# A change to a kernel

A Trainium2 kernel in raw Bass. Each change is traced through the code before it is run; then its result is given, and at the end why.

## The inputs

From the reference program:

~~~python
kernel_name = 'mk_adaln_d1_jaxref_r4_11f3d8'
~~~

The reference program's inputs, by name, type and shape:

~~~text
L0_attn_hidden_states: float32 [4, 1024, 512]
L0_attn_q_w: float32 [512, 512]
L0_attn_q_b: float32 [512]
L0_attn_k_w: float32 [32, 512]
L0_attn_k_b: float32 [32]
L0_attn_v_w: float32 [32, 512]
L0_attn_v_b: float32 [32]
L0_attn_o_w: float32 [512, 512]
L0_attn_o_b: float32 [512]
L0_ffn_SU_ug: float32 [512]
L0_ffn_SU_dp: float32 [2048]
L0_ffn_Wscale_ug: float32 [4096]
L0_ffn_Wscale_dp: float32 [512]
L0_ffn_W_up: float32 [2048, 512]
L0_ffn_W_gate: float32 [2048, 512]
L0_ffn_W_down: float32 [512, 2048]
L0_c: float32 [4, 512]
L0_wmod: float32 [512, 3072]
~~~

## The kernel

This version passes the check below. Parts that the changes do not touch are left out, as marked.

~~~python
import concourse.bass as bass
from concourse import mybir
from contextlib import ExitStack
F32 = mybir.dt.float32
F32R = mybir.dt.float32r
ALU = mybir.AluOpType
ACT = mybir.ActivationFunctionType
AX = mybir.AxisListType
P = 128
D = 512
KT = D // P
HEADS = 16
HD = D // HEADS
GROUPS = KT
FF = 2048
FT = FF // P
HALF = 512
SCALE = HD ** -0.5
EPS = 1e-5
BIG = 2.0 ** 100
UNITS = [
    [(0, 0, 512, 0)], [(1, 128, 384, 0), (3, 384, 128, 384)], [(2, 256, 256, 0), (6, 768, 256, 256)],
    [(0, 512, 512, 0)], [(1, 512, 512, 0)], [(2, 512, 512, 0)],
    [(3, 512, 512, 0)], [(4, 512, 512, 0)], [(5, 640, 384, 0), (7, 896, 128, 384)],
]
NU = len(UNITS)
PART_ENDS, PARTS_OF_HEAD = (4, 8), 2
TRIANGLES = {u: [col for kt, q0, _, col in parts if q0 == kt * P]
             for u, parts in enumerate(UNITS) if any(q0 == kt * P for kt, q0, _, _ in parts)}
BLOCKS_AT = {(kt, q0 // P + n): (u, col + n * P) for u, parts in enumerate(UNITS) for kt, q0, w, col in parts for n in range(w // P)}
PAIRS, FIRST_UNITS = 4, 3
SUMMED_UNITS = (4, 5, 6, 7)
PR_SLOTS = 2 * FIRST_UNITS + (NU - FIRST_UNITS) + 2
FIRST_PART_UNITS = 6
WEIGHED = [
    [(0, 0, (0, 4)), (1, 0, (1, 5)), (2, 0, (2, 6)), (3, 0, (3, 7)), (0, "sum", ((0, 3), (6, 7))), (1, "sum", ((0, 2), (6, 6))),
     (2, 1, (2, 6)), (3, 1, (3, 7)), (0, "sum", ((1, 3),)), (1, 1, (1, 5)), (2, 2, (2, 6)), (3, 2, (3, 7)), (0, 1, (4,)), (0, 2, (4,)),
     (1, 2, (5,)), (2, 6, (6,)), (3, 6, (7,))],
    [(0, 3, (4,)), (1, 3, (5,)), (2, 3, (6,)), (3, 3, (3, 7)), (0, 4, (4,)), (1, 4, (5,)), (2, 4, (6,)), (0, "sum", ((3, 3), (5, 7))),
     (1, 5, (5,)), (2, 5, (6,)), (3, 4, (7,)), (1, "sum", ((1, 2), (5, 6))), (2, "sum", ((0, 1), (5, 5))), (3, 5, (7,)),
     (0, "sum", ((2, 3), (7, 7))), (3, 7, (7,)), (1, "sum", ((2, 2), ("all", 6))), (2, "sum", ((1, 1), ("all", 5))),
     (3, "sum", ((0, 0), ("all", 4))), (0, "sum", (("all", 7),))],
]
SLOTS = [
    [(3, 0, 512, 0)], [(4, 0, 512, 0)], [(5, 0, 512, 0)], [(6, 0, 512, 0)], [(7, 0, 512, 0)], [(7, 512, 512, 0)],
    [(6, 512, 384, 0), (0, 0, 128, 384)], [(2, 0, 384, 0), (4, 512, 128, 384)], [(5, 512, 256, 0), (1, 0, 256, 256)],
]
NS = len(SLOTS)
FIRST_PART = {qt: i for i, parts in enumerate(SLOTS) for qt, k0, _, _ in parts if qt >= 4 and k0 == 0}
AHEAD = 2
STATS = {(1, 4): 0, (1, 8): 1, (2, 4): 2, (2, 8): 3, (3, 4): 4, (3, 8): 5, (4, 4): 6, (4, 8): 7}
ROOT_STEP = 5
NORM_ROWS = {(6, 1): 0, (6, 4): 1, (6, 7): 2, (7, 1): 3, (7, 4): 4, (7, 7): 5, (8, 2): 6, (8, 6): 7}
OUT_TILES = {5: {2: 0, 6: 1}, 6: {2: 2, 6: 3}, 7: {2: 4, 6: 5}, 8: {2: 6, 6: 7}}
BIAS_STEP, BIAS_UNIT = 4, 7
ROWS = {(9, 4): (0, 0), (9, 8): (0, 1), (10, 4): (0, 2), (10, 8): (0, 3), (11, 4): (1, 0), (11, 8): (1, 1), (12, 4): (1, 2), (12, 8): (1, 3)}
KV_STEP = 13
TOP_UNIT, FIRST_WEIGHED = 2, 6
STACK_UNITS = (3, 7)
FIRST_PARTS, LATER_PARTS = (0, 1), (2, 5, 3, 4)
PART_ROWS = 32
PART_BANKS = (2, 7)
# ... lines 63 to 74 stand in the diff
TAIL_TILES = {3: 0, 4: 1, 5: 2, 8: 3, 9: 4, 10: 5, 13: 6, 14: 7}
NT = HALF // P
UG_RING, D_RING = 3, 4
STORE_AFTER, LOAD_BEFORE, FIRST_LOADS = 1, 1, 4
PLAIN = 2
FIRST_HALVES = PLAIN * FT
ITEMS, TOKENS = 7, HALF // 2
UP_FIRST, UP_SECOND, UP_LAST, BOTH, SECONDS, ALL_GATE, GATE_FIRST = 0, 1, 3, 5, 4, 6, 2
BOTH_BANK, GATES_BANK = 2, 3
ADDED, BOTH_ADDED, GATES_ADDED, PART_ADDED, FIRST_ADDED, FIRST_MULTIPLIED = 5, 1, 2, 3, 4, 5
HALVES_RING = 3
INPUT_STEPS = {13: (0, 1, 3), 14: (4, 5, 6), 15: (2,)}
INPUT_SUMS = {2: 0, 4: 1, 5: 2, 6: 3}
SUMS_MADE = {4: 1, 5: 2, 6: 3, 2: 4}
def probs_slot(H, u):
    return H % 2 * FIRST_UNITS + u if u < FIRST_UNITS else FIRST_UNITS + u
def output_place(t):
    return (PAIRS - 1 - t % PAIRS) * 2 + t // PAIRS
def feature(g):
    return (g - 2) % FT if g >= FIRST_HALVES else g % FT
def side_work(H, heads):
    b, n = divmod(H, HEADS)
# ... lines 97 to 103 stand in the diff
        for i in range(NS):
            units[i].append(("max", H + AHEAD, i))
    if H == 0:
# ... lines 107 to 112 stand in the diff
        for u, t in OUT_TILES.get(n, {}).items():
            units[u].insert(0, ("out", b - 1, t))
    if H - n + HEADS < heads:
        for u in range(NU):
            if (n, u) in ROWS:
                ends[u].append(("rows", b + 1, *ROWS[n, u]))
        if n == KV_STEP:
            units[2].insert(0, ("kv", b + 1, 0))
            units[5].insert(0, ("kv", b + 1, 1))
            units[8].append(("v", b + 1))
    for kind in ("across", "along"):
        for i, (_, at, u) in enumerate(f for f in FOLDS if f[0] == kind):
            if at == left:
                ends[u].append((kind, i))
    for kind, where in (("turn", TURNS), ("had", HADS)):
        for k, (at, u) in enumerate(where):
            if at == left:
                ends[u].append((kind, k))
    return begin, units, ends
def side_before():
    order = [("rows", 0, 0, k) for k in range(KT)] + [("rows", 0, 1, 0), ("rows", 0, 1, 1), ("q", 0, 0)]
    order += [("rows", 0, 1, 2), ("rows", 0, 1, 3), ("kv", 0, 0), ("q", 0, 1), ("kv", 0, 1)]
    return order + [("max", 0, i) for i in range(NS)] + [("top", 0), ("v", 0)]
def side_places(B):
    order = side_before()
    for H in range(B * HEADS):
        begin, units, ends = side_work(H, B * HEADS)
        order += begin + [key for u in range(NU) for key in units[u] + ends[u]]
    return {key: place for place, key in enumerate(order)}
class Chain:
    def __init__(self, engine, sem):
        self.engine, self.sem, self.base, self.n = engine, sem, 0, 0
    def link(self, instruction):
        self.n += 1
        instruction.then_inc(self.sem, 1)
        self.engine.wait_ge(self.sem, self.base + self.n)
def program(nc, io, B, S):
    TT = S // P
    assert S == 2 * HALF and TT == 8 and B > 1
    x1_dram = nc.dram_tensor("x1_dram", (B, TT, P, D), F32).ap()
    gains_dram = nc.dram_tensor("gains_dram", (2, B, D), F32).ap()
    inverse_dram = nc.dram_tensor("inverse_sums_dram", (4, S), F32).ap()
    qw_dram = nc.dram_tensor("qw_split_dram", (GROUPS, P, 2, KT, P), F32).ap()
    across_dram = nc.dram_tensor("down_across_dram", (FF, D), F32).ap()
    down_dram = nc.dram_tensor("down_split_dram", (FF, 2, D), F32).ap()
    items_dram = nc.dram_tensor("upgate_items_dram", (FT, P, 2, ITEMS, 2 * P), F32).ap()
    dram = dict(x1=x1_dram, gains=gains_dram, inverse=inverse_dram, qw=qw_dram, across=across_dram, down=down_dram, items=items_dram)
    ctx = ExitStack()
    with ctx:
        def sem(name):
            return ctx.enter_context(nc.semaphore(name))
        def place(stack, name, shape, dt=F32):
            return stack.enter_context(nc.sbuf_tensor(name, shape, dt))
        banks = ctx.enter_context(nc.psum_tensor("banks", [P, 8, HALF], F32))
        K = dict(
            ident=place(ctx, "ident", [P, P]), had=place(ctx, "hadamard", [P, P], F32R),
            mod=place(ctx, "mod", [P, 4, KT, B]), eps=place(ctx, "eps", [P, 1]), scratch=place(ctx, "scratch", [P, 1]),
            su=place(ctx, "signs", [P, KT + FT]), sug=place(ctx, "scale_upgate", [P, 2, FT]),
        )
        with ExitStack() as s:
            A = dict(
                ht=place(s, "h_t_split", [P, 2, KT, S], F32R), x=place(s, "x", [P, TT, D]),
                kvw=place(s, "kvw_split", [P, 2, KT, P], F32R), kv=place(s, "kv", [P, S]),
                qs=place(s, "q_split", [P, 2, S], F32R), qw=place(s, "qw_group", [P, 2, KT, P], F32R),
                masked_scores=place(s, "masked_scores", [P, 2, HALF]), mask=place(s, "mask_row", [P, HALF]),
                pr=place(s, "probs", [P, PR_SLOTS, HALF]), qst=place(s, "q_stacks", [P, 4, S], F32R), og=place(s, "o_group", [P, 3, S]),
                kst=place(s, "k_stack", [P, 2, S], F32R), vs=place(s, "values", [P, 2, TT, HD]), oraw=place(s, "o_and_sums", [P, 2, HALF]),
                ot=place(s, "o_split", [P, 2, KT, S], F32R), ow=place(s, "ow_split", [P, 2, KT, D], F32R),
                x1xr=place(s, "x1_and_residual", [P, 4, D]), ga=place(s, "gain_row", [P, D]),
                ob=place(s, "output_bias", [P, D]), across=place(s, "across", [P, P]),
                kvb=place(s, "kvb", [P, 1]), qb=place(s, "qb_group", [P, 1]),
                m1=place(s, "max_all", [P, 8]), nm=place(s, "neg_max", [P, 2 * 8], F32R), mr=place(s, "neg_max_rows", [16, 2, P], F32R),
                sums=place(s, "sums", [P, S // HD]), ones=place(s, "ones", [P, HD]), st6=place(s, "ln_stats", [P, TT, 6]), mv=place(s, "ln_mean_var", [P, TT, 2]),
                rs=place(s, "ln_rstd", [P, 3, TT]),
            )
        with ExitStack() as s:
            place(s, "under_fold", [P, 2 * KT * S])
            W = dict(fold=place(s, "fold_split", [P, 2, 2, D], F32R))
            with ExitStack() as first:
                W["raw"] = place(first, "fold_raw", [P, FOLD_RING, D])
            W["again"] = place(s, "fold_again", [P, FOLD_RING, D])
            W["across"] = A["across"]
# ... lines 195 to 204 left out
        with ExitStack() as s:
            F = dict(
                x1=[place(s, "x1_in0", [P, NT, D])], xn=place(s, "x1_normed", [P, KT, HALF]),
# ... lines 208 to 211 left out
            F["wr"].append(place(s, "w_ring1", [P, 2, KT, 2, P], F32R))
# ... lines 213 to 215 left out
            F["st6"], F["mv"], F["rs"] = A["st6"][:, 0:NT, :], A["mv"][:, 0:NT, :], A["rs"][:, 0:2, 0:NT]
            place(s, "under_h2", [P, 2 * S + 4 * TT * HD - 3 * HALF])
            F["ht"].append(place(s, "h2_t_split1", [P, 2, KT, HALF], F32R))
            F["x1"].append(place(s, "x1_in1", [P, NT, D]))
            F["gbw"], F["out_sb"] = place(s, "gbw", [P, B, D]), place(s, "out_sb", [P, NT, D])
        with ExitStack() as s:
            place(s, "under_items", [P, 2 * NT * D + 2 * KT * HALF + 2 * KT * HALF + KT * HALF])
            N = dict(wq=[place(s, f"items_ring{n}", [P, 2, ITEMS, 2 * P], F32R) for n in range(2)])
            place(s, "under_items2", [P, 38 * HALF])
            N["wq"].append(place(s, "items_ring2", [P, 2, ITEMS, 2 * P], F32R))
# ... lines 226 to 256 left out
def phase(nc, io, dram, B, S, sem, banks, K, A, W, Z, F, N):
    TT = S // P
    ALL = B * HEADS
# ... lines 260 to 262 left out
    across_rows, down_rows, items_dram = dram["across"], dram["down"], dram["items"]
# ... lines 264 to 274 left out
    raw, fold, again, across = W["raw"], W["fold"], W["again"], W["across"]
# ... lines 276 to 352 left out
    def side_taken(engine, key):
        r, use = slot(key)
        engine.wait_ge(side_free[r], use)
# ... lines 356 to 359 left out
    with nc.Block() as block:
        @block.sync
        def _(sp):
# ... lines 363 to 371 left out
            def load_max(H):
                s = H % 4
                side_taken(sp, ("top", H))
# ... lines 375 to 395 left out
                sp.dma_start(xr[:, t % 2, :], io["x"][b, t]).then_inc(xr_in[t % 2], 16)
            def load_gains(b):
                if b:
                    sp.wait_ge(x1_ready, b * TT)
                else:
                    sp.wait_ge(gains_out, 32)
                sp.dma_start(ga[:], gains_dram[0, b:b + 1].to_broadcast([P, D])).then_inc(ga_in, 16)
                sp.dma_start(ob[:], io["ob"].to_broadcast([P, D])).then_inc(ob_in, 16)
            def store_tile(b, t):
                sp.wait_ge(x1_ready, b * TT + t + 1)
                sp.dma_start(x1_dram[b, t], x1[:, t % 2, :]).then_inc(x1_out[t % 2], 16)
                if t + 2 < TT:
                    load_residual(b, t + 2)
            def load_rows(b, t):
                for k in range(KT):
                    side_taken(sp, ("rows", b - 1, 1, k))
                sp.dma_start(x[:, t, :], io["x"][b, t]).then_inc(x_in[t], 16)
            def load_block(blk):
                b, h = divmod(blk, 2)
                if blk >= 2:
                    sp.wait_ge(out_ready, (blk - 1) * NT)
                if h == 0:
                    for n in range(2):
                        sp.wait_ge(x1_out[n], 16 * (b + 1) * TT // 2)
                sp.dma_start(fx1[h][:], x1_dram[b, h * NT:(h + 1) * NT].rearrange("t p n -> p t n")).then_inc(fx1_in, 16)
            def load_upgate(g):
                if g >= UG_RING:
                    sp.wait_ge(ug_ready, g - UG_RING + 1)
                if g - UG_RING >= FIRST_HALVES - FT:
                    sp.wait_ge(items_lo, g - UG_RING - (FIRST_HALVES - FT) + 1)
                    sp.wait_ge(weights_summed, g - UG_RING - (FIRST_HALVES - FT) + 1)
                sp.dma_start(ugr[g % UG_RING][:], io["w_ug"][g % FT]).then_inc(ug_in[g % UG_RING], 16)
            def load_items(n):
                if n == 2:
                    sp.wait_ge(ug_done, FIRST_HALVES)
                    for half in range(2):
                        sp.wait_ge(items_out[half], 16 * (FT // 2 - 1))
                if n == HALVES_RING + 1:
                    sp.wait_ge(items_out[0], 16 * FT // 2)
                    sp.wait_ge(products_made, ITEMS)
                if n == FT:
                    sp.wait_ge(items_out[1], 16 * FT // 2)
                if n >= HALVES_RING + 2:
                    sp.wait_ge(products_made, ITEMS * (n - HALVES_RING + 1))
                r = (n - 2) % HALVES_RING
                sp.dma_start(wq[r][:].bitcast(F32), items_dram[feature(FIRST_HALVES + n)]).then_inc(items_in[r], 16)
            def load_down(g):
                if g == 0:
                    sp.wait_ge(scored, ALL * NU)
                    for n in range(2):
                        sp.wait_ge(fold_out[n], 16 * FT)
                if g >= D_RING:
                    sp.wait_ge(d_done, g - D_RING + 1)
                sp.dma_start(dr[g % D_RING][:].bitcast(F32), down_rows[feature(g) * P:(feature(g) + 1) * P]).then_inc(d_in[g % D_RING], 16)
            def store_block(blk):
                b, h = divmod(blk, 2)
                for t in range(NT):
                    sp.wait_ge(out_ready, blk * NT + t + 1)
                    sp.dma_start(io["out"][b, h * NT + t], out_sb[:, t, :]).then_inc(stored, 16)
            def network(g):
                blk, f = divmod(g, FT)
                if g + UG_RING < FIRST_HALVES:
                    load_upgate(g + UG_RING)
                if 2 <= g + 2 < STEPS and g:
                    load_down(g + 2)
                if FIRST_HALVES + 2 <= g + HALVES_RING < STEPS:
                    load_items(g + HALVES_RING - FIRST_HALVES)
                if f == X_STEP:
                    if blk:
                        store_block(blk - 1)
                    if blk + 1 < BLOCKS:
                        load_block(blk + 1)
                if blk == 0 and f in TAIL_TILES:
                    store_tile(B - 1, TAIL_TILES[f])
                if g == FT - 1:
                    sp.wait_ge(x1_ready, B * TT)
                    sp.dma_start(gbw[:], gains_dram[1:2].to_broadcast([P, B, D])).then_inc(gbw_in, 16)
            def step(H):
                b, n = divmod(H, HEADS)
                begin, _, _ = side_work(H, ALL)
# ... lines 476 to 482 stand in the diff
                    load_max(H + 1)
                if begin and begin[0][1] + 1 < ALL // 4:
                    fetch_group(begin[0][1] + 1)
                if ALL - H == BLOCK_IN:
                    load_block(0)
                if H:
                    gather(H - 1)
                if H == FLOOR_STEP + 1:
                    sp.wait_ge(gains_ready, 1)
                    for gain in range(2):
# ... lines 493 to 498 stand in the diff
                    for t in OUT_TILES.get(n, {}).values():
                        store_tile(b - 1, t)
                if b == 0 and n < TT // 2 and B > 1:
                    for t in (2 * n, 2 * n + 1):
                        load_rows(1, t)
                if n >= KV_STEP and b + 2 < B:
                    for t in range(3 * (n - KV_STEP), min(TT, 3 * (n - KV_STEP) + 3)):
                        load_rows(b + 2, t)
                left = ALL - H
                if left == BLOCK_IN:
                    load_upgate(0)
                if left == AHEAD + 1:
                    for i in range(NS - SLOTS_SIDE, NS):
                        side_taken(sp, ("max", ALL - 1, i))
                    load_upgate(1)
            def begin():
                wmv = io["wmod"].rearrange("(k p) (m n) -> m p k n", p=P, n=D)
                wmk = io["wmod"].rearrange("(k p) (m n) -> k p m n", p=P, n=D)
                def load_part(m):
                    sp.dma_start(wm[m], wmv[m]).then_inc(wm_in[m], 16)
                sp.dma_start(ct, io["cT"]).then_inc(c_in, 16)
                for t in range(TT // 2):
                    sp.dma_start(x[:, t, :], io["x"][0, t]).then_inc(x_in[t], 16)
                for k in range(KT):
                    for m in FIRST_PARTS:
                        sp.dma_start(wm[m][:, k, :], wmk[k, :, m, :]).then_inc(wm_first_in[k], 16)
                for t in range(TT // 2, TT):
                    sp.dma_start(x[:, t, :], io["x"][0, t]).then_inc(x_in[t], 16)
                sp.dma_start(q_raw, io["qwT"].rearrange("(k p) n -> p k n", p=P)).then_inc(qw_raw_in, 16)
                for r in range(3):
                    sp.dma_start(kv_raw[:, :, r * HD:(r + 1) * HD], io["kwT"].rearrange("(k p) n -> p k n", p=P)).then_inc(kvw_in, 16)
                sp.dma_start(kv_raw[:, :, 96:P], io["vwT"].rearrange("(k p) n -> p k n", p=P)).then_inc(kvw_in, 16)
                sp.dma_start(qb[:], io["qb"][0]).then_inc(qw_in, 16)
                load_part(2)
                for r in range(3):
                    sp.dma_start(kvb[r * HD:(r + 1) * HD, :], io["kb"]).then_inc(kvb_in, 16)
                sp.dma_start(kvb[96:P, :], io["vb"]).then_inc(kvb_in, 16)
                load_part(5)
                sp.wait_ge(part_done, 1)
                load_part(3)
                load_part(4)
                for h in range(2):
                    side_taken(sp, ("q", 0, h))
                for H in range(3):
                    load_stack(H)
                sp.wait_ge(qw_split_ready, KT)
                for G in range(GROUPS):
                    sp.dma_start(qw_dram[G], q_split[:, :, :, G * P:(G + 1) * P].bitcast(F32)).then_inc(qw_out, 16)
                load_max(0)
                for to, of in ((had_raw, io["had"]), (su[:, 0:KT], io["su_ug"]), (su[:, KT:], io["su_dp"]), (sug[:], io["ws_ug"]),
                               (wsd, io["ws_dp"].to_broadcast([B, D]))):
                    sp.dma_start(to, of).then_inc(small_in, 16)
                sp.dma_start(ow_raw[:], io["owT"].rearrange("(k p) n -> p k n", p=P)).then_inc(ow_in, 16)
                sp.wait_ge(qw_out, 16 * GROUPS)
                fetch_group(1)
            begin()
            for H in range(ALL):
                step(H)
            gather(ALL - 1)
            sp.wait_ge(pv_done, ALL * PARTS_OF_HEAD)
            load_down(0)
            load_upgate(2)
            spread_inverses(ALL // 4 - 1)
            load_down(1)
            load_down(2)
            load_gains(B - 1)
            for t in range(2):
                load_residual(B - 1, t)
            for n in range(2):
                sp.wait_ge(gathered[n], 80 * ALL // 2)
            for g in range(STEPS):
                network(g)
            store_block(BLOCKS - 1)
            sp.wait_ge(stored, 16 * BLOCKS * NT)
            sp.wait_ge(qw_in, 32 * B * GROUPS - 16)
            sp.wait_ge(kvb_in, 64)
        @block.scalar
        def _(act):
            def modulate(key):
                _, b, h, k = key
# ... lines 579 to 609 left out
            def load_fold(kind, i):
                if kind == "across":
                    if i == 0:
                        act.dma_start(across[:], io["across"]).then_inc(across_in, 16)
# ... lines 614 to 619 left out
            def store_fold(key):
                kind, i = key
                side_taken(act, key)
                if kind == "across":
# ... lines 624 to 626 left out
            def fold_halves(key):
                kind, i = key
                use = (FT if kind == "along" else 0) + i
# ... lines 630 to 634 left out
                if kind == "across":
# ... lines 636 to 638 left out
            def fold_transfers(H, u):
                for kind in ("across", "along"):
                    for i, (_, left, at) in enumerate(f for f in FOLDS if f[0] == kind):
                        if (ALL - left) * NU + at + STORE_AFTER == H * NU + u:
                            store_fold((kind, i))
                        if kind == "across" and i < FOLD_RING and (ALL - H, u) == (FOLDS[0][1] + 1, FIRST_LOADS + i):
                            load_fold(kind, i)
                        if kind == "along" and i == 0 and (ALL - left) * NU == H * NU + u + LOAD_BEFORE:
# ... lines 647 to 765 left out
            def side_step(keys):
                for key in keys:
                    if key[0] == "rows":
                        modulate(key)
                    elif key[0] in ("across", "along"):
# ... lines 771 to 797 left out
            def step(H):
                b, n = divmod(H, HEADS)
                begin, units, ends = side_work(H, ALL)
# ... lines 801 to 803 left out
                if begin and H > 8:
                    for half in range(2):
                        round_group(H // 4 - 2, half)
                side_step(begin)
                for u in range(NU):
# ... lines 809 to 821 left out
                    side_step(units[u])
# ... lines 823 to 825 left out
                    if H % 4 == 1 and not begin and u in (6, 7):
                        round_group(H // 4 - 2, u - 6)
                    fold_transfers(H, u)
                    left = ALL - H
                    if left == CROSS_LEFT and u == 6:
                        round_crossed(0, range(KT))
                    if (left, u) == (CAST_LEFT, 2):
# ... lines 833 to 945 left out
        def _(dve):
            chain = Chain(dve, dve_step)
            def reduce_slot(key):
# ... lines 949 to 952 left out
                if i >= NS - 2:
                    side_taken(dve, ("max", H, i - 2))
                for qt, k0, w, col in SLOTS[i]:
                    out, part = m1[:, qt:qt + 1], side[:, r, col:col + w]
                    if k0 + w == (qt + 1) * P:
                        if k0:
                            side_taken(dve, ("max", H, FIRST_PART[qt]))
# ... lines 960 to 964 left out
            def negate_maxima(H):
                for i in range(NS - SLOTS_SIDE, NS):
                    side_taken(dve, ("max", H, i))
# ... lines 968 to 978 left out
            def split_rows(key):
                _, b, h, k = key
                i, at = h * KT + k, slice(h * HALF, (h + 1) * HALF)
                side_taken(dve, key)
                nc.vector.tensor_tensor(ht[:, 1, k, at], kv[:, i % 2 * HALF:(i % 2 + 1) * HALF], ht[:, 0, k, at].bitcast(F32),
                                        ALU.subtract).then_inc(ht_lo, 1)
            def stack_keys(b, h):
                at = slice(h * HALF, (h + 1) * HALF)
                side_taken(dve, ("kv", b, h))
# ... lines 988 to 1014 left out
            def project_rest(key):
                side_taken(dve, key)
# ... lines 1017 to 1023 left out
            def block_statistics(nb, t):
# ... lines 1025 to 1027 left out
                if t == NT - 1:
                    chain.link(last)
                    for n in range(NT):
# ... lines 1031 to 1035 left out
            def block_rows(nb, t):
                nc.vector.tensor_scalar(xn[:, t, :], fx1[nb % 2][:, t, :], F["mv"][:, t, 0:1], F["rs"][:, 1, t:t + 1],
                                        ALU.subtract, ALU.mult).then_inc(xn2_ready, 1)
            def cross(nb, stage):
                if stage == 0 and nb:
                    dve.wait_ge(h2_ready, nb * KT)
                elif stage == 0:
                    for k in range(KT):
                        side_taken(dve, ("turn", k))
# ... lines 1045 to 1149 left out
            def halves(g):
# ... lines 1151 to 1162 left out
                if f == 1:
                    for t in range(NT):
# ... lines 1165 to 1167 left out
            def around(g):
                blk, f = divmod(g, FT)
                nb = blk + 1
                if f == STATS_STEP:
                    for t in range(NT):
                        block_statistics(nb, t)
                if f == NORM_STEP:
                    block_inverses(nb)
                    for t in range(NT):
                        block_rows(nb, t)
# ... lines 1178 to 1184 left out
            def outputs(blk):
# ... lines 1186 to 1188 left out
                dve.wait_ge(stored, 16 * blk * NT)
                for t in range(NT):
                    if t < NT - 1:
                        dve.wait_ge(acc_done, blk * (NT - 1) + t + 1)
# ... lines 1193 to 1197 left out
                if blk < PLAIN - 1:
                    for t in range(NT):
                        residual(blk, t)
            def residual(blk, t):
                dve.wait_ge(acc_read, blk * NT + t + 1)
# ... lines 1203 to 1215 left out
                        scale_group(ALL // 4 - 2, half)
                    invert_sums(ALL // 4 - 1)
                if nb < PLAIN and f in HAD_STEPS:
                    for k in HAD_STEPS[f]:
                        had_rest(nb, k, free_bank(g, k)).then_inc(ht2_lo, 1)
                if blk == 0 and f in TAIL_TILES:
                    t = TAIL_TILES[f]
                    dve.wait_ge(projected, t + 1)
                    gained(B - 1, t, free_bank(g, 0)).then_inc(tail_read, 1)
                    dve.wait_ge(tail_read, t + 1)
                    with_residual(B - 1, t)
                weighted(g)
                if 0 <= made < FT:
                    rest_of_sums(made)
                if g == 1:
                    for half in range(2):
                        scale_group(ALL // 4 - 1, half)
                if g in (0, 2):
                    for half in range(2):
                        split_group(ALL // 4 - 2 + g // 2, half)
                if f == 0 and blk:
                    outputs(blk - 1)
                if ahead:
                    around(g)
            def side_step(keys):
                for key in keys:
                    if key[0] == "rows":
                        split_rows(key)
                    elif key[0] == "q":
                        split_queries(key)
                    elif key[0] == "out":
                        project_tile(key)
                    elif key[0] == "along":
                        fold_rest(key)
                    elif key[0] == "shifts":
                        shifts(key)
                    elif key[0] == "had":
                        had_rest(0, key[1], side[:, slot(key)[0], :]).then_inc(side_free[slot(key)[0]], 1)
                    elif key[0] == "max":
                        reduce_slot(key)
                        if key[2] == NS - 1:
                            negate_maxima(key[1])
            def step(H):
                b, n = divmod(H, HEADS)
                begin, units, ends = side_work(H, ALL)
                G = H // 4 - 1
                if H % 4 == 1 and H > 4:
                    if begin and G:
                        for half in range(2):
                            scale_group(G - 1, half)
                    invert_sums(G)
                    if begin and G:
                        for half in range(2):
                            split_group(G - 1, half)
                if H in PROJECTION_STEPS:
                    for k in range(2):
                        projection_weights(2 * PROJECTION_STEPS.index(H) + k)
                side_step(begin)
                for u in range(NU):
                    side_step(units[u])
                    side_step(ends[u])
                    if u in PART_ENDS:
                        for key in (key for before in units[u - 4:u + 1] for key in before if key[0] == "out"):
                            project_rest(key)
                    if n == KV_STEP and b + 1 < B and u in STACK_UNITS:
                        stack_keys(b + 1, STACK_UNITS.index(u))
                    prepare(H, u)
                    if H % 4 == 1 and not begin and u == PART_ENDS[0]:
                        for half in range(2):
                            scale_group(G - 1, half)
                    if H % 4 == 1 and not begin and u == PART_ENDS[1]:
                        for half in range(2):
                            split_group(G - 1, half)
                    if b + 1 < B:
                        if (n, u) in STATS:
                            layer_norm_statistics(nc, dve, chain, T, b + 1, STATS[n, u])
                        if (n, u) == (ROOT_STEP, 2):
                            layer_norm_inverses(nc, dve, chain, T, b + 1)
                    left = ALL - H
                    if left == STAT_LEFT and 3 <= u < 3 + NT:
# ... lines 1296 to 1303 stand in the diff
                        crossed_rest(0, (2 * u - 14, 2 * u - 13))
                    if (left, u) == (CAST_LEFT, 4):
                        split_upgate(0)
            def split(hi, lo, raw):
                chain.link(nc.vector.tensor_copy(hi, raw))
                return nc.vector.tensor_tensor(lo, raw, hi.bitcast(F32), ALU.subtract)
            def shifts(key):
                r = side_filled(dve, key)
                for n in range(2):
                    last = nc.vector.scalar_tensor_tensor(out=mod[:, 2 + n], in0=side[:, r, n * KT * B:(n + 1) * KT * B].rearrange("p (k b) -> p k b", k=KT),
                                                          scalar=float(n), in1=su[:, 0:KT].unsqueeze(2).to_broadcast([P, KT, B]),
                                                          op0=ALU.add, op1=ALU.mult)
                last.then_inc(side_free[r], 1)
            def early():
                nc.vector.memset(cs, 0.0).then_inc(cs_clear, 1)
                nc.vector.memset(eps[:], EPS)
                nc.vector.memset(kst[96:98, :, :].bitcast(F32), 1.0)
                first_statistics(0, range(TT // 2))
                first_aggregates(0, first_stats)
                first_inverses(0, first_sd, first_rs)
                first_statistics(1, range(TT // 2, TT - 1))
                dve.wait_ge(shifts_done, 1)
                for n in range(2):
                    last = nc.vector.tensor_scalar(mod[:, n], shift_banks[:, n], float(n), None, ALU.add)
                last.then_inc(mod_ready, 1)
                first_statistics(1, [TT - 1])
                first_aggregates(1, T["stats_ready"])
            def first_statistics(h, tiles):
                for t in tiles:
                    dve.wait_ge(x_in[t], 16)
                    last = nc.vector.bn_stats(T["st6"][:, t, :], x[:, t, :])
                if t % (TT // 2) == TT // 2 - 1:
                    chain.link(last)
            def first_aggregates(h, done):
                for t in range(h * TT // 2, (h + 1) * TT // 2):
                    last = nc.vector.bn_aggr(T["mv"][:, t, :], T["st6"][:, t, :])
                last.then_inc(done, 1)
            def first_inverses(h, deviations, done):
                at = slice(h * TT // 2, (h + 1) * TT // 2)
                dve.wait_ge(deviations, 1)
                nc.vector.reciprocal(T["rs"][:, 1, at], T["rs"][:, 0, at]).then_inc(done, 1)
                dve.wait_ge(done, 1)
                for t in range(h * TT // 2, TT if h else 2):
                    nc.vector.tensor_scalar(x[:, t, :], x[:, t, :], T["mv"][:, t, 0:1], T["rs"][:, 1, t:t + 1],
                                            ALU.subtract, ALU.mult).then_inc(T["first_xn"], 1)
            def floor(stage):
                g = part_rows[1][both]
                if stage == 0:
                    dve.wait_ge(part_copied, 2)
                    dve.wait_ge(small_in, 80)
                    chain.link(nc.vector.tensor_scalar(signs, g, 0.0, 2.0, ALU.is_ge, ALU.mult))
                elif stage == 1:
                    chain.link(nc.vector.tensor_scalar(signs, signs, 1.0, None, ALU.subtract))
                elif stage == 2:
                    chain.link(nc.vector.scalar_tensor_tensor(out=sizes, in0=g, scalar=-1.0, in1=g, op0=ALU.mult, op1=ALU.max))
                elif stage == 3:
                    chain.link(nc.vector.scalar_tensor_tensor(out=gains, in0=sizes, scalar=0.25, in1=signs, op0=ALU.max, op1=ALU.mult))
                else:
                    last_rows = gains[PART_ROWS:PART_ROWS + B]
                    nc.vector.tensor_tensor(last_rows, last_rows, wsd, ALU.mult).then_inc(gains_ready, 1)
            def projection_weights(k):
                if k == 0:
                    dve.wait_ge(ow_in, 16)
                chain.link(nc.vector.tensor_copy(ow[:, 0, k, :], ow_raw[:, k, :]))
                nc.vector.tensor_tensor(ow[:, 1, k, :], ow_raw[:, k, :], ow[:, 0, k, :].bitcast(F32), ALU.subtract)
            def prepare(H, u):
                if (H, u) == (0, NU - 1):
                    dve.wait_ge(small_in, 80)
                    nc.vector.tensor_scalar(su[:, KT:], su[:, KT:], float(FF) ** -0.5, None, ALU.mult)
                    chain.link(nc.vector.tensor_scalar(su[:, 0:KT], su[:, 0:KT], float(D) ** -0.5, None, ALU.mult))
                    nc.vector.tensor_copy(had[:], had_raw).then_inc(had_ready, 1)
                if H == FLOOR_STEP and u < FLOORS:
                    floor(u)
            early()
            before = side_before()
            for key in before:
                side_step([key])
                if key == ("rows", 0, 0, 0):
                    first_inverses(1, T["sd_ready"], T["rs_ready"])
                if key[0] == "kv":
# ... lines 1384 to 1394 left out
        def _(pe):
# ... lines 1396 to 1425 left out
            def values(key):
                b = key[1]
                for h in range(2):
                    side_taken(pe, ("kv", b, h))
# ... lines 1430 to 1467 left out
            def fold_tile(key):
                kind, i = key
                if kind == "across":
# ... lines 1471 to 1473 left out
                    last = nc.tensor.matmul(side[:, r, :], across[:], raw[:, i % FOLD_RING, :], start=True, stop=True)
# ... lines 1475 to 1479 left out
            def turn(nb, k, bank):
                pe.wait_ge(xn2_ready, (nb + 1) * NT)
                for t in range(NT):
# ... lines 1483 to 1489 left out
            def up_gate(g):
                blk, f, s = g // FT, g % FT, g % 2
                pe.wait_ge(ug_ready, g + 1)
                if g == 0:
                    for k in range(KT):
                        side_taken(pe, ("had", k))
# ... lines 1496 to 1584 left out
            def down(g, first=0, end=NT):
                blk, f, s = g // FT, g % FT, g % 2
                if first == 0:
# ... lines 1588 to 1593 left out
                    elif f == 0:
                        pe.wait_ge(acc_read, blk * NT)
                for t in range(first, end):
# ... lines 1597 to 1599 left out
                    if f == FT - 1 and t < NT - 1:
                        last.then_inc(acc_done, 1)
                if end == NT:
                    last.then_inc(d_done, 1)
            def side_step(keys):
                for key in keys:
# ... lines 1606 to 1617 left out
                    elif key[0] in ("across", "along"):
# ... lines 1619 to 1649 left out
            def weigh(H, part):
                b = H // HEADS
                if part == 0:
                    pe.wait_ge(masked, H * len(TRIANGLES) + FIRST_UNITS)
                    pe.wait_ge(exped, H * NU + FIRST_PART_UNITS)
                    if H % HEADS == 0:
                        side_taken(pe, ("v", b))
# ... lines 1657 to 1705 left out
            for H in range(ALL):
                begin, units, ends = side_work(H, ALL)
                side_step(begin)
                for u in range(NU):
                    score(H, u)
                    side_step(units[u])
# ... lines 1712 to 1723 left out
            for g in range(FIRST_HALVES, STEPS):
                half_products(g)
                for i in range(2):
                    beside_halves(g, i)
                    down(g - 1, i * NT // 2, (i + 1) * NT // 2)
# ... lines 1729 to 1734 left out
def kernel(**inputs):
# ... lines 1736 to 1740 left out
    B, S, _ = x.shape
# ... lines 1742 to 1745 left out
    arrays = dict(
# ... lines 1747 to 1756 left out
        had=hadamard(P), across=lay(np.kron(hadamard(FT), np.eye(P // FT, dtype=np.float32))),
# ... lines 1758 to 1764 left out
~~~

## The check

Each version is built for the chip and then run in the instruction-level simulator with its race detector on. The run must end, and the outputs must be finite and agree with the reference within bounds. A version can fail by a data race, a semaphore race, a deadlock, NaN or inf, wrong values, a read of memory that it has not written, or a refusal by the build. The simulator fills memory that was never written with NaN and refuses most reads of bytes that still belong to an earlier tile.

## Change 1, to the kernel above

~~~diff
--- before.py
+++ after.py
@@ -63,12 +63,13 @@
 BESIDE_MAXIMA = {("max", 0, 2 * k + 1): k for k in range(KT)}
 FIRST_TOP_UNIT = 6
 SHIFTS_STEP, SHIFTS_UNIT = 1, 4
-FLOOR_STEP, FLOORS = 6, 5
+FLOOR_STEP, FLOORS = 13, 5
 PROJECTION_STEPS = (1, 5)
-FOLDS = [("across", left, u) for left, us in ((18, (4, 8)), (17, (4, 8)), (16, (4, 8)), (15, (2, 4, 6, 8)), (14, (4, 8)), (13, (4, 8)), (12, (4, 8))) for u in us]
-FOLDS += [("along", left, u) for left, us in ((10, (4, 8)), (9, (4, 8)), (8, (4, 8)), (7, (2, 4, 6, 8)), (6, (4, 8)), (5, (4, 8)), (4, (4, 8))) for u in us]
+FOLDS = [("across", left, u) for left in range(18, 10, -1) for u in (4, 8)]
+FOLDS += [("along", left, u) for left, us in ((10, (4, 8)), (9, (4, 8)), (8, (4, 8)), (7, (4, 8)), (6, (2, 4, 6, 8)), (5, (4, 8)), (4, (4, 8))) for u in us]
 FOLD_RING = 4
 BLOCK_IN, STAT_LEFT, NORM_LEFT, CROSS_LEFT, CAST_LEFT = 7, 6, 5, 2, 1
+NORM_TILES = {(5, 4): 0, (5, 7): 1, (4, 1): 2, (4, 4): 3}
 TURNS, HADS = [(4, 6), (3, 4), (3, 6), (3, 8)], [(1, 1), (1, 3), (1, 5), (1, 7)]
 X_STEP, STATS_STEP, DEV_STEP, NORM_STEP, CROSS_STEP, HI_STEP = 1, 4, 5, 5, 8, 10
 TURN_STEPS, HAD_STEPS = {6: (0, 1), 7: (2, 3)}, {11: (0, 1), 12: (2, 3)}
@@ -97,7 +98,7 @@
     left = heads - H
     begin, units, ends = [], [[] for _ in range(NU)], [[] for _ in range(NU)]
     if n % 4 == 1 and H + 3 < heads:
-        begin = [("q", (H + 3) // 4, h) for h in range(2)]
+        begin = [("q", (H + 3) // 4, 0)]
     if 0 < H < heads - 1:
         units[TOP_UNIT].append(("top", H + 1))
     if 0 < H < heads - AHEAD:
@@ -107,6 +108,8 @@
         for place, key in enumerate([("max", 1, i) for i in range(NS)] + [("max", 2, i) for i in range(NS)]):
             units[place // 2].append(key)
         units[FIRST_TOP_UNIT].append(("top", 1))
+    if begin:
+        units[0].append(("q", (H + 3) // 4, 1))
     if H == SHIFTS_STEP:
         units[SHIFTS_UNIT].append(("shifts",))
     if b:
@@ -476,7 +479,8 @@
                 if H > 4 and H % 4 == 1:
                     spread_inverses(H // 4 - 1)
                 for key in begin:
-                    side_taken(sp, key)
+                    for h in range(2):
+                        side_taken(sp, ("q", key[1], h))
                 if H + 3 < ALL:
                     load_stack(H + 3)
                 if H + 1 < ALL:
@@ -493,6 +497,7 @@
                         sp.dma_start(gains_dram[gain], gains[gain * PART_ROWS:gain * PART_ROWS + B]).then_inc(gains_out, 16)
                 if b and n == 2:
                     load_gains(b - 1)
+                if b and n == 3:
                     load_residual(b - 1, 0)
                     load_residual(b - 1, 1)
                 if b:
@@ -1296,8 +1301,8 @@
                         block_statistics(0, u - 3)
                     if (left, u) == (NORM_LEFT, 3):
                         block_inverses(0)
-                    if left == NORM_LEFT and 4 <= u < 4 + NT:
-                        block_rows(0, u - 4)
+                    if (left, u) in NORM_TILES:
+                        block_rows(0, NORM_TILES[left, u])
                     if left == CROSS_LEFT and u in (1, 4):
                         cross(0, u // 3)
                     if left == CROSS_LEFT and u in (7, 8):
~~~

### Trace

1. The diff, hunk by hunk.
- FLOOR_STEP goes 6 → 13. This moves `floor(u)` on the vector engine and the `gains_dram` store on sync.
- FOLDS: the "across" and "along" lists get new steps.
- NORM_TILES is new. It places `block_rows(0, t)` at (5,4), (5,7), (4,1), (4,4).
- `begin` holds only ("q", G, 0). ("q", G, 1) is appended to `units[0]`.
- Sync waits for both halves through `key[1]`.
- The two first `load_residual` calls move from n == 2 to n == 3, touching `x1xr` and `xr_in`.
- The vector `step` consults NORM_TILES instead of four consecutive units of left 5.

2. FOLDS counts. FT = 16. The new across list has lefts 18 to 11, eight of them with two units each: 16. The new along list has 2+2+2+2+4+2+2 = 16. Both match, so `fold_out` still ends at 16·FT per kind if each tile stores once, and `load_down(0)` waits for that value.

3. First and last trips of across. FOLDS[0] is still ("across", 18, 4), so the first four loads stay at left 19, units 4 to 7. Tile 15 moves from (12,8) to (11,8). With STORE_AFTER = 1 its store index is that of (10,0). The first along tile is (10,4), so with LOAD_BEFORE = 1 its load lies at (10,3).

4. Can the along load overwrite raw rows still being read? `raw` is placed in the inner stack `first`, which closes before `again` is placed, so the two share bytes (4·512 floats). `store_fold` does `side_taken(act, key)`, and for ("across", 15) that comes at (10,0) on the scalar queue, three units before the load at (10,3). A taken side slot means that the matmul which read `raw` has finished. The overlay closes on that wait. The wait for the DRAM round trip stands in left-out lines of `load_fold`; in program order the store is ahead of the load, so such a wait can be met.

5. The raw area against x. `under_fold` covers 2·KT·S, the size of `ht`; `fold` is 2048 floats and `raw` 2048, together the 4096 of `x`. With B = 4, the first raw load is at H = 45, unit 4, after the last ("rows", 3, …) at (44,8). Neither end moves.

6. The split of q. At H = 1, n % 4 == 1, `begin` = [("q",1,0)] and `units[0]` ends with ("q",1,1), behind the max key. `side_places` builds its order from `begin + units + ends`, so every engine sees the same slot numbers. `begin[0][1]` is still the group. The printed test `if begin` on each engine stays true on the same steps.

7. Does sync now deadlock, waiting in step H for a key of unit 0? Sync waits for ("q",G,0) and ("q",G,1), then issues `load_stack(H+3)`, `load_max(H+1)` and `fetch_group(G+1)`. Unit 0 of H needs head H's stack (step H−3), and its max keys for H+2 need the stack loaded in step H−1. `load_max(H+1)` waits for ("top",H+1), which sits in unit 2 and so is later anyway. The weights for group G were fetched one group earlier. Nothing in unit 0 needs a transfer from the same sync step: no cycle.

8. Overwrite of the query weights or `qs`. `fetch_group(G+1)` follows both waits, so both halves' matmuls have read `qw`. `load_stack(H+3)` also follows both. Middle trip H = 13: group 4, the first of the next batch. The previous group's stacks were loaded at steps 9 to 12. The waits of the splits on those loads are left out; the second half only comes later than it did.

9. The last q. H+3 < ALL and n % 4 == 1 give H = ALL−7, so left = 7 = BLOCK_IN. `load_block(0)` writes `x1_in0`, which starts where `ht` starts, and ("q", last, 1) now reads `ht` in unit 0 of that same step. Is it ordered? Sync executes the two-half loop before `if ALL - H == BLOCK_IN: load_block(0)`, so both sides are taken first. A loop over `begin` alone would have raced in `load_stack(H+3)`, which reads both halves of `qs`; the added `for h in range(2)` closes it.

10. NORM_TILES. `block_inverses(0)` runs at (5,3), before tile 0 at (5,4). `turn` waits `xn2_ready >= NT` = 4, and the first turn is at (4,6); the vector queue issues tile 3 at (4,4), two units earlier. The increments are one per tile, four in all. No later statistics overwrite `mv` or `rs` meanwhile, because `layer_norm_statistics` needs b+1 < B and the next `block_statistics(nb, t)` belongs to the network.

11. `load_residual`. For b = 1 it is at H = 19 instead of 18. The first `OUT_TILES` entry is n = 5, and NORM_ROWS starts at (6,1). Sync issues both loads two steps before that; later tiles come from `store_tile`, also after n = 3. `load_gains` stays at n == 2.

12. Floor. Stages 0 to 4 run at H = 13, units 0 to 4; each of the first four goes through `chain.link`. Sync waits `gains_ready >= 1` at H = 14 and makes two stores, reaching `gains_out` 32. `load_gains(0)` at H = 18 waits for 32. The final `gbw` read is much later. Counts and order hold for B = 4 (ALL = 64).

13. Do `part_rows`, `signs`, `sizes`, `gains`, `wsd` live until H = 14? They are views whose places are left out. Buffers that first get written between H = 7 and 14 would be dangerous: `split_group(0)` runs at H = 9 and `split_group(1)` at H = 13, which write attention output. `ga`, `ob` and the residual half of `x1xr` are first overwritten at H = 18 or later, after the `gains_out` wait. The printed lines place none of these views in `ot`, so this stays an open risk and no fault is shown.

14. Weighing. The forecast is a pass. The riskiest new access visible is the second-half query matmul reading `ht` in the same step as `load_block(0)`; it is closed by `side_taken(sp, ("q", key[1], h))`. The remaining doubt is the longer life of the floor rows, where an overlap would give wrong values or a race.

Verdict before the run: it passes the check (chance of passing: 71 in 100).

### Result

The version deadlocked.

~~~text
DeadlockException: Deadlock detected!
simulate(): machine quiescent with 19 timeline(s) still parked — deadlock:
  Core 0: ACT waits for an instruction of its own.
  Core 0: ACT is stuck at I-4448 (DMACopy, kernel.py:624): fold_out1 (Sem202) is 112 and m
~~~

## Trying a fix

The message parks ACT at line 624 on `fold_out1`, which is 112; the target is cut off. By line numbers the copy ends the left-out part of `load_fold`. 112 is seven odd "across" stores, tiles 1 to 13; the target is likely 128. `(ALL - left) * NU == H * NU + u + LOAD_BEFORE` omits `at`, so the "along" loads start at left 11, unit 8, not at (10,3) as step 3 says. The new "across" list puts tile 15 at (11,8), so `STORE_AFTER` puts its store at (10,0), behind that load in ACT's own stream. The old list stored it at (11,0). The load must follow the store and precede the tile at (10,4). Adding `at` gives (10,3) and leaves the new spread intact.

~~~diff
--- before.py
+++ after.py
@@ -649,5 +649,5 @@
                         if kind == "across" and i < FOLD_RING and (ALL - H, u) == (FOLDS[0][1] + 1, FIRST_LOADS + i):
                             load_fold(kind, i)
-                        if kind == "along" and i == 0 and (ALL - left) * NU == H * NU + u + LOAD_BEFORE:
+                        if kind == "along" and i == 0 and (ALL - left) * NU + at == H * NU + u + LOAD_BEFORE:
                             for first in range(FOLD_RING):
                                 load_fold(kind, first)
~~~

Tile 15's store is issued at (10,0), three units before the loads at (10,3), so both store counts can reach 128. The first "along" product at (10,4) still follows the loads. Slot order, ring counts and memory places stay the same. The deadlock may have hidden a later fault, in the last query half, the spread `block_rows` or the longer life of the floor rows; each looks ordered in the printed lines, so a pass is likelier. Chance of passing: 80 in 100.

The patched version passed the check.

The pass bears out the order: with `at` in the test, the stored count is reached before the loads. It cures the fault; it was not run on a chip. It gives up lead: four units less between the "along" loads and their first tile. Ending the "across" list by (11,6) would also do. That the copy sits in `load_fold` and waits for 128 rests on left-out lines. No run tested the other hunks alone.

## Why change 1 failed

The deciding rule: one engine issues its instructions in program order, so a wait can be met only by what other queues do or by what the same engine has already issued. Here the load is triggered one unit before the start of the first along tile's step, and the store one unit after the across tile's own unit.

Before the change the last across tile stood at (12,8), so its store came eight units ahead of the loads. A chip would likely hang too (not run): the Trainium skill's DMA page puts semaphore waits on the issuing sequencer before dispatch, and the increment comes from a DMA not yet issued.

The trace in hindsight. Step 3 went wrong: "its load lies at (10,3)". It added `at` = 4 to the load test, but the printed line for along has only `(ALL - left) * NU`; the store test four lines above does add `at`.

Step 4 inherited this with "three units before the load at (10,3)", "The overlay closes on that wait" and "in program order the store is ahead of the load, so such a wait can be met". None of these held for the failing version, where the side wait for tile 15 also came behind the load; they hold in the patched version. It had rightly thought of a round-trip wait, so the correct index would have led to the deadlock.

Step 2 called `fold_out` "per kind". The printed `for n in range(2)` with `16 * FT`, together with the count in the message, fits two alternating semaphores that each serve both kinds.

Step 13 left the floor rows as an open risk; the patched version keeps `FLOOR_STEP` 13 and passes.

To carry over. When a schedule table moves, substitute its numbers into each printed trigger expression exactly as written, since a load and a store may use different terms. Then check that every wait on an in-order issuing queue comes after the same queue's own issues that satisfy it.
